# A change to a kernel

A Trainium2 kernel in raw Bass. Each change is traced through the code before it is run; then its result is given, and at the end why.

## The inputs

From the reference program:

~~~python
kernel_name = 'mk_prb_d1_jaxref_r8_3587d5'
~~~

The reference program's inputs, by name, type and shape:

~~~text
L0_attn_x: float32 [8, 1024, 128]
L0_attn_Wq: float32 [6, 128, 128]
L0_attn_bq: float32 [6, 128]
L0_attn_Wk: float32 [6, 128, 128]
L0_attn_bk: float32 [6, 128]
L0_attn_Wv: float32 [6, 128, 128]
L0_attn_bv: float32 [6, 128]
L0_attn_Wo: float32 [6, 128, 128]
L0_attn_bo: float32 [6, 128]
L0_attn_omega: float32 [6, 8, 8]
L0_attn_g1: float32 [6, 128]
L0_attn_be1: float32 [6, 128]
L0_attn_W1: float32 [6, 128, 512]
L0_attn_bf1: float32 [6, 512]
L0_attn_W2: float32 [6, 512, 128]
L0_attn_bf2: float32 [6, 128]
L0_attn_g2: float32 [6, 128]
L0_attn_be2: float32 [6, 128]
L0_ffn_weight_q: int8 [128, 128]
L0_ffn_weight_scale: float32 [128]
L0_ffn_bias: float32 [128]
~~~

## The kernel

This version passes the check below.

~~~python
import concourse.bass as bass
from concourse import mybir
from contextlib import ExitStack
F32 = mybir.dt.float32
BF16 = mybir.dt.bfloat16
I8 = mybir.dt.int8
I32 = mybir.dt.int32
ALU = mybir.AluOpType
ACT = mybir.ActivationFunctionType
AX_X = mybir.AxisListType.X
P = 128
L = 6
H = 16
D = 8
M = 8
FE = 2 * M
NG = 2
CH = 4
T = CH * P
HC = P // 2
NH = 2 * CH
NB = 16
U = L * NB
FIRST_DUE = 38
D1 = D + 1
FF = 512
FB = FF // P
LN_EPS = 1e-5
ATT_EPS = 1e-6
Q_EPS = 1e-6
HEAD_SCALE = D ** -0.25
SQ_SCALE = (0.5 * D ** -0.5) ** 0.5
ROUND = 12582912.0
C_ID = 0
C_CAUSAL = C_ID + P
C_STATE = C_CAUSAL + HC
C_OM = C_STATE + 4 * 2 * D1
C_SQ = C_OM + 32
C_EVEN = C_SQ + 32
C_ODD = C_EVEN + 1
C_EPS = C_ODD + 1
C_POW = C_EPS + CH
C_ALL = C_POW + CH
V_BK, V_BQ, V_G1, V_BE1, V_G2, V_BE2, V_BF1 = 0, 1, 2, 3, 4, 5, 6
V_OM = V_BF1 + FB
NV = V_OM + M
R_BV, R_G1, R_BE1, R_BF2, R_G2, R_BE2, R_BON = range(7)
NR = 7
W_Q, W_K, W_V, W_O, W_1, W_2 = 0, P, 2 * P, 3 * P, 4 * P, 4 * P + FF
W_ALL = 4 * P + 2 * FF
LOADS = 4
def build(nc, x, Wq, Wk, Wv, Wo, W1, W2, vectors, rows, bo_first, be2_last, wq_t, wscale, bias, const, out):
    x_v = x.rearrange("b (k n p) d -> (b k) p n d", n=CH, p=P)
    out_v = out.rearrange("b (k n p) d -> (b k) p n d", n=CH, p=P)
    W2_v = W2.rearrange("l (f p) n -> l p f n", p=P)
    with ExitStack() as ctx:
        def sb(name, shape, dt=F32):
            return ctx.enter_context(nc.sbuf_tensor(name, shape, dt))
        def sem(name):
            return ctx.enter_context(nc.semaphore(name))
        cst = sb("cst", [P, C_ALL])
        w = sb("w", [P, 2, W_ALL])
        r = sb("r", [P, 2, NR, P])
        bo0 = sb("bo0", [P, P])
        q_rows = sb("q_rows", [P, 3, P])
        vec = sb("vec", [P, L, NV])
        b_sq = sb("b_sq", [P, L, 2])
        om = sb("om", [P, L, 32])
        wi8 = sb("wi8", [P, P // 4], I32)
        wi = sb("wi", [P, P], BF16)
        x_tok = sb("x_tok", [P, NB, T])
        x_dim = sb("x_dim", [P, NB, T])
        xin = sb("xin", [P, 2, T])
        z0 = sb("z0", [P, T])
        qk = sb("qk", [P, 2, T])
        sq = sb("sq", [P, 2, T])
        pairs = sb("pairs", [P, 4, T])
        qf = sb("qf", [P, 2, NG, T])
        kf = sb("kf", [P, NG, T])
        qm = sb("qm", [P, NG, 2, T])
        ktok = sb("ktok", [P, NG, T])
        vbd = sb("vbd", [P, 2, CH, H, 2 * D1])
        pw = sb("pw", [P, 2, 4, T])
        cum = sb("cum", [P, 2, NH, 4 * D1])
        st = sb("st", [P, NH, NG, 8 * D1])
        rden = sb("rden", [P, 2, 2, 2 * H])
        a_tok = sb("a_tok", [P, 2, 2, P])
        a_dim = sb("a_dim", [P, T])
        t1 = sb("t1", [P, T])
        t2 = sb("t2", [P, T])
        stats = sb("stats", [P, 4, CH, 6])
        mv = sb("mv", [P, 4, CH, 2])
        vep = sb("vep", [P, 4, CH])
        rstd = sb("rstd", [P, 4, CH])
        spare = sb("spare", [P, 1])
        warm = sb("warm", [P, 1])
        z1 = sb("z1", [P, T])
        z2 = sb("z2", [P, T])
        h1 = sb("h1", [P, 2, T])
        h1_dim = sb("h1_dim", [P, T])
        relu = sb("relu", [P, FB, T])
        xe = sb("xe", [P, T])
        ze = sb("ze", [P, T])
        qe = sb("qe", [P, 2, T])
        amax = sb("amax", [P, 3, CH])
        qT = sb("qT", [P, T], BF16)
        acc = qe[:, 1, :]
        res = sb("res", [P, 2, T])
        back = xin
        X = ctx.enter_context(nc.psum_tensor("X", [P, 4, 512], F32))
        B = ctx.enter_context(nc.psum_tensor("B", [P, 512], F32))
        G = [ctx.enter_context(nc.psum_tensor(f"G{i}", [P, 512], F32)) for i in range(3)]
        ident = cst[:, C_ID:C_ID + P]
        names = """table_loaded vec_loaded const_loaded q_rows_summed heads_loaded weights_loaded rows_summed om_ready bsq_ready warmed vbd_set cum_set
            x_loaded0 x_loaded1 stats0 mv0 vep0 rstd0 z0_ready z0_transposed x0_dim x0_tok
            projected operands_ready paired0 paired1 logits_ready features_ready q_masked v_projected v_stored
            k_transposed ktok_stored scores_ready pw_ready kv_ready state_added state_ready
            attended den_ready rden_ready att_ready att_transposed adim_stored
            o_projected t1_ready stats1 mv1 vep1 rstd1 z1_ready z1_transposed h1_scaled h1_ready h1_dim_ready
            hidden_ready relu_ready ff_down t2_ready stats2 mv2 vep2 rstd2 z2_ready z2_transposed
            x_scaled x_stored xdim_stored
            xe_loaded e_stats e_mv e_vep e_rstd ze_ready amax_ready e_scale e_inverse e_scaled e_rounded e_ready
            e_transposed qT_ready e_product e_rescaled x_shifted e_summed e_stored0 e_stored1 back_loaded0 back_loaded1 out_stored wi_ready""".split()
        s = {n: sem(n) for n in names}
        class Clock:
            def __init__(self, eng):
                self.eng = eng
            def wait(self, name, u, per, k):
                if u >= 0:
                    self.eng.wait_ge(s[name], per * u + k)
            def wait_state(self, u, k):
                if u >= 0:
                    self.eng.wait_ge(s["state_added"], (2 * NH - 1) * (u // 2) + NH * (u % 2) + k)
        def state_adds(u):
            return NH - u % 2
        class Step:
            def __init__(self, i):
                def unit(lag, end=U):
                    return i + lag if 0 <= i + lag < end else None
                self.i = i
                self.pre, self.x, self.p = unit(4, NB), unit(3, NB), unit(2)
                self.f, self.a, self.b, self.c = unit(1), unit(0), unit(-1), unit(-2)
                self.d = unit(-3, U - NB)
                self.more = self.c is not None and self.c < U - NB
            def quant(self, k):
                e, off = divmod(self.i - 2 - k, 5)
                return e if off == 0 and 0 <= e < NB else None
        steps = [Step(i) for i in range(-4, U + 2)]
        due = FIRST_DUE
        for g in steps[2:]:
            if g.i > 0:
                due += 17 - 9 * (g.x is not None) - 18 * (g.quant(4) is not None) + 9 * (g.d is None)
            products = [u for u in (g.b, g.b, g.b, g.b, g.p, g.p) if u is not None]
            extra = min(max(due // 4, 0), 3 * len(products))
            due -= 4 * extra
            g.pieces = [1] * 6
            for k in range(6):
                if (g.b if k < 4 else g.p) is not None:
                    g.pieces[k] = 4 if extra >= 3 * len(products) else 2 if extra else 1
                    extra -= g.pieces[k] - 1
                    products.pop()
        freed = {"wo": ("t1_ready", 1, 1), "k": ("operands_ready", 4, 2), "q": ("operands_ready", 4, 4), "kv": ("state_added", 0, 0),
                 "ff": ("t2_ready", 1, 1), "v": ("v_stored", 2, 2), "kt0": ("ktok_stored", 2, 1),
                 "kt1": ("ktok_stored", 2, 2), "z1": ("h1_dim_ready", 1, 1), "h0": ("relu_ready", 4, 1),
                 "h1": ("relu_ready", 4, 2), "h2": ("relu_ready", 4, 3), "h3": ("relu_ready", 4, 4),
                 "z2": ("xdim_stored", 1, 1), "x0": ("x0_dim", 1, 1), "att": ("adim_stored", 1, 1),
                 "eT": ("qT_ready", 1, 1), "e": ("e_rescaled", 1, 1)}
        bank_of, tenant_before = {}, {}
        ring = []
        for g in steps:
            for what, u in (("wo", g.b), ("ff", g.c), ("k", g.p), ("z2", g.d), ("eT", g.quant(4)), ("kt0", g.f), ("kt1", g.f),
                            ("z1", g.b), ("q", g.p), ("v", g.f), ("h0", g.b), ("h1", g.b), ("e", g.quant(4)), ("h2", g.b),
                            ("kv", g.f), ("h3", g.b), ("x0", g.x), ("att", g.a)):
                if u is not None:
                    bank_of[what, u] = G[len(ring) % 3]
                    tenant_before[what, u] = ring[-3] if len(ring) > 2 else None
                    ring.append((what, u))
        block = ctx.enter_context(nc.Block())
        @block.sync
        def _(sp):
            ck = Clock(sp)
            def load_x(b):
                sp.dma_start(xin[:, b % 2, :].rearrange("p (n d) -> p n d", n=CH), x_v[b, :, :, :])\
                    .then_inc(s[f"x_loaded{b % 2}"], 16)
            def load_heads(l):
                i = l % 2
                sp.dma_start(w[:, i, W_K:W_K + P], Wk[l, :, :]).then_inc(s["heads_loaded"], 16)
                sp.dma_start(w[:, i, W_Q:W_Q + P], Wq[l, :, :]).then_inc(s["heads_loaded"], 16)
                sp.dma_start(w[:, i, W_V:W_V + P], Wv[l, :, :]).then_inc(s["heads_loaded"], 16)
            def load_layer(l):
                i = l % 2
                sp.dma_start(r[:, i, :, :].rearrange("p a b -> p (a b)"), rows[l, :, :].to_broadcast([P, NR * P]))\
                    .then_inc(s["weights_loaded"], 16)
                sp.dma_start(w[:, i, W_O:W_O + P], Wo[l, :, :]).then_inc(s["weights_loaded"], 16)
                sp.dma_start(w[:, i, W_1:W_1 + FF], W1[l, :, :]).then_inc(s["weights_loaded"], 16)
                sp.dma_start(w[:, i, W_2:W_2 + FF].rearrange("p (f n) -> p f n", f=FB), W2_v[l, :, :, :])\
                    .then_inc(s["weights_loaded"], 16)
            def blocks(t):
                return t.rearrange("p (n d) -> p n d", n=CH)
            def store_result(c):
                b = c - (U - NB)
                ck.wait("x_stored", c, 1, 1)
                ck.wait(f"back_loaded{b % 2}", b // 2, 16, 16)
                sp.dma_start(out_v[b, :, :, :], blocks(x_tok[:, b, :])).then_inc(s["out_stored"], 16)
            load_x(0)
            sp.dma_start(cst[:, :], const).then_inc(s["table_loaded"], 16)
            sp.dma_start(vec[:, :, :], vectors.rearrange("l p v -> p l v")).then_inc(s["vec_loaded"], 16)
            load_heads(0)
            load_x(1)
            sp.dma_start(bo0[:, :], bo_first.to_broadcast([P, P])).then_inc(s["const_loaded"], 16)
            load_layer(0)
            sp.dma_start(wi8[:, :], wq_t).then_inc(s["const_loaded"], 16)
            sp.dma_start(q_rows[:, 0, :], wscale.unsqueeze(0).to_broadcast([P, P])).then_inc(s["const_loaded"], 16)
            sp.dma_start(q_rows[:, 1, :], bias.unsqueeze(0).to_broadcast([P, P])).then_inc(s["const_loaded"], 16)
            sp.dma_start(q_rows[:, 2, :], be2_last.to_broadcast([P, P])).then_inc(s["const_loaded"], 16)
            for g in steps:
                if g.pre is not None and g.pre + 1 < NB and g.pre >= 1:
                    ck.wait("z0_ready", g.pre - 1, 1, 1)
                    load_x(g.pre + 1)
                if g.i == 0:
                    load_heads(1)
                    load_layer(1)
                if g.c is not None and g.c % NB == 0 and NB <= g.c < U - NB:
                    l = g.c // NB
                    ck.wait("ff_down", g.c - 1, 1, 1)
                    ck.wait("x_stored", g.c - 1, 1, 1)
                    sp.wait_ge(s["weights_loaded"], 16 * LOADS * (l + 1))
                    load_heads(l + 1)
                    load_layer(l + 1)
                e = g.quant(0)
                if e is not None:
                    ck.wait("ze_ready", e - 1, 1, 1)
                    ck.wait("x_shifted", e - 1, 1, 1)
                    sp.dma_start(blocks(xe[:, :]), x_v[e, :, :, :]).then_inc(s["xe_loaded"], 16)
                e = g.quant(6)
                if e is not None:
                    ck.wait("e_summed", e, 1, 1)
                    sp.dma_start(out_v[e, :, :, :], blocks(res[:, e % 2, :])).then_inc(s[f"e_stored{e % 2}"], 16)
                if g.b is not None and g.b >= U - NB:
                    b = g.b - (U - NB)
                    ck.wait(f"e_stored{b % 2}", b // 2, 16, 16)
                    if b >= 2:
                        ck.wait("x_stored", g.b - 2, 1, 1)
                    sp.dma_start(blocks(back[:, b % 2, :]), out_v[b, :, :, :]).then_inc(s[f"back_loaded{b % 2}"], 16)
                if g.i - 3 >= U - NB:
                    store_result(g.i - 3)
                if g.p is not None:
                    ck.wait("logits_ready", g.p - 1, 4, 4)
                    for j in range(2):
                        if j == 1 and g.b is not None:
                            ck.wait("hidden_ready", g.b, 4, 1)
                        for term in range(2):
                            src = (qk, sq)[term]
                            ck.wait("operands_ready", g.p, 4, 2 * j + term + 1)
                            for i in range(NG):
                                row = 32 * (2 * j + i) + 16 * term
                                if 2 * j + term > 0:
                                    ck.wait(f"paired{i}", g.p, 64, 32 * j + 16 * term)
                                sp.dma_start(pairs[row:row + 16, :, :], src[HC * i:HC * (i + 1), j, :])\
                                    .then_inc(s[f"paired{i}"], 16)
            store_result(U - 1)
            sp.wait_ge(s["e_stored0"], 8 * NB)
            sp.wait_ge(s["e_stored1"], 8 * NB)
            sp.wait_ge(s["out_stored"], 16 * NB)
        @block.tensor
        def _(pe):
            ck = Clock(pe)
            mm = pe.matmul
            pe.wait_ge(s["table_loaded"], 16)
            def bank(what, u):
                before = tenant_before[what, u]
                if before is not None and before[0] == "kv":
                    ck.wait_state(before[1], state_adds(before[1]))
                elif before is not None:
                    name, per, k = freed[before[0]]
                    ck.wait(name, before[1], per, k)
                return bank_of[what, u]
            def weights(u, at, n=P):
                return w[:, u // NB % 2, at:at + n]
            def wide(to, coef, src, pieces):
                n = T // pieces
                for k in range(pieces):
                    last = mm(to[:, k * n:(k + 1) * n], coef, src[:, k * n:(k + 1) * n], start=True, stop=True)
                return last
            def project(f, j, pieces):
                if f % NB == 0 and j == 0:
                    pe.wait_ge(s["heads_loaded"], 48 * (f // NB + 1))
                if j == 0:
                    if f < NB:
                        ck.wait("x0_dim", f, 1, 1)
                    else:
                        ck.wait("xdim_stored", f - NB, 1, 1)
                wide(bank("kq"[j], f), weights(f, (W_K, W_Q)[j]), x_dim[:, f % NB, :], pieces).then_inc(s["projected"], 1)
            def logits(f):
                if f == 0:
                    pe.wait_ge(s["om_ready"], L + 1)
                ck.wait("pw_ready", f - 1, 8, 8)
                for row in range(4):
                    rows4 = slice(32 * row, 32 * row + 32)
                    ck.wait(f"paired{row % 2}", f, 64, 32 * (row // 2) + 32)
                    for c in range(4):
                        last = mm(X[32 * c:32 * c + 32, row, :], om[rows4, f // NB, :], pairs[rows4, c, :], start=True, stop=True,
                                  tile_position=(32 * row, 32 * c))
                    last.then_inc(s["logits_ready"], 1)
            def values_in(f):
                to = bank("v", f)
                for n in range(CH):
                    last = mm(to[:, n * P:(n + 1) * P], x_dim[:, f % NB, n * P:(n + 1) * P], weights(f, W_V),
                              start=True, stop=True)
                last.then_inc(s["v_projected"], 1)
            def transpose_keys(f, g):
                ck.wait("features_ready", f, 4, g + 1)
                to = bank(("kt0", "kt1")[g], f)
                for n in range(CH):
                    last = pe.transpose(to[:, n * P:(n + 1) * P], kf[:, g, n * P:(n + 1) * P], ident)
                last.then_inc(s["k_transposed"], 1)
            def scores(a, m):
                if m == 0:
                    ck.wait("features_ready", a, 4, 4)
                    ck.wait("q_masked", a, 4, 4)
                for row in range(4):
                    if m:
                        ck.wait("pw_ready", a, 8, row + 1)
                rows4 = [slice(32 * row, 32 * row + 32) for row in range(4)]
                for np_ in range(2):
                    n = 2 * m + np_
                    for g in range(NG):
                        for row in range(4):
                            for h in range(2):
                                tok = slice(n * P + HC * h, n * P + HC * (h + 1))
                                at = 256 * np_ + P * g
                                last = mm(X[HC * h:HC * (h + 1), row, at:at + P].rearrange("p (v t) -> p v t", v=2),
                                          kf[rows4[row], g, tok], qm[rows4[row], g, :, tok], start=True, stop=True,
                                          tile_position=(32 * row, HC * h))
                            if np_ == 1 and g == 1:
                                last.then_inc(s["scores_ready"], 1)
            def keys_values(f):
                ck.wait("ktok_stored", f, 2, 2)
                ck.wait("v_stored", f, 2, 2)
                to = bank("kv", f)
                for n in range(CH):
                    for g in range(NG):
                        for t in range(4):
                            head = 8 * g + 2 * t
                            at = (n * NG + g) * 4 * D1
                            last = mm(to[32 * t:32 * t + 32, at:at + 4 * D1], ktok[:, g, n * P + 32 * t:n * P + 32 * t + 32],
                                      vbd[:, f % 2, n, head:head + 2, :], start=True, stop=True, tile_position=(0, 32 * t))
                last.then_inc(s["kv_ready"], 1)
            def attend_states(a, m):
                if m == 0:
                    ck.wait("state_ready", a, 1, 1)
                    ck.wait("att_ready", a - 1, 2, 2)
                else:
                    ck.wait("att_ready", a, 2, 1)
                for cp in range(2):
                    for g in range(NG):
                        for t in range(4):
                            n, i = 2 * m + t // 2, t % 2
                            tok = n * P + HC * cp + 32 * i
                            at = (cp * H + 8 * g) * D1
                            mm(B[32 * t:32 * t + 32, at:at + 8 * D1], qf[:, a % 2, g, tok:tok + 32],
                               st[:, 2 * n + cp, g, :], start=(cp == 0 and g == 0), stop=False,
                               tile_position=(0, 32 * t), skip_group_check=True)
            def attend_values(a, m):
                ck.wait("pw_ready", a, 8, 4 * m + 4)
                for head in range(H):
                    g, row, e = head // 8, head % 8 // 2, head % 2
                    for t in range(4):
                        np_, i = t // 2, t % 2
                        at = 256 * np_ + P * g + HC * e + 32 * i
                        last = mm(B[32 * t:32 * t + 32, 0:2 * H * D1].rearrange("p (c h k) -> p c h k", c=2, h=H)[:, :, head, :],
                                  pw[:, m, row, at:at + 32], vbd[:, a % 2, 2 * m + np_, head, :].rearrange("p (c k) -> p c k", c=2),
                                  start=False, stop=(head == H - 1), tile_position=(0, 32 * t), skip_group_check=True)
                last.then_inc(s["attended"], 1)
            def transpose_att(a):
                ck.wait("att_ready", a, 2, 2)
                to = bank("att", a)[:, :].rearrange("p (m n c i) -> p m n c i", m=2, n=2, c=2)
                for m in range(2):
                    for cp in range(2):
                        last = pe.transpose(to[:, m, :, cp, :], a_tok[:, m, cp, :], ident)
                last.then_inc(s["att_transposed"], 1)
            def project_out(b):
                ck.wait("adim_stored", b, 1, 1)
                if b % NB == 0:
                    pe.wait_ge(s["weights_loaded"], 16 * LOADS * (b // NB + 1))
                to = bank("wo", b)
                for n in range(CH):
                    last = mm(to[:, n * P:(n + 1) * P], a_dim[:, n * P:(n + 1) * P], weights(b, W_O), start=True, stop=True)
                last.then_inc(s["o_projected"], 1)
            def transpose_z(what, u, z, ready, done):
                ck.wait(ready, u, 1, 1)
                to = bank(what, u)
                for n in range(CH):
                    last = pe.transpose(to[:, n * P:(n + 1) * P], z[:, n * P:(n + 1) * P], ident)
                last.then_inc(s[done], 1)
            def hidden(b, k, pieces):
                if k == 0:
                    ck.wait("h1_dim_ready", b, 1, 1)
                wide(bank(("h0", "h1", "h2", "h3")[k], b), weights(b, W_1 + k * P), h1_dim[:, :], pieces).then_inc(s["hidden_ready"], 1)
            def feed_down(c, half):
                if half == 0:
                    ck.wait("relu_ready", c, 4, 4)
                    bank("ff", c)
                to = bank_of["ff", c]
                for n in (2 * half, 2 * half + 1):
                    for k in range(FB):
                        last = mm(to[:, n * P:(n + 1) * P], relu[:, k, n * P:(n + 1) * P], weights(c, W_2 + k * P),
                                  start=(k == 0), stop=(k == FB - 1))
                if half == 1:
                    last.then_inc(s["ff_down"], 1)
            def transpose_quantised(e):
                ck.wait("e_ready", e, 1, 1)
                to = bank("eT", e)
                for n in range(CH):
                    last = pe.transpose(to[:, n * P:(n + 1) * P], qe[:, 0, n * P:(n + 1) * P], ident)
                last.then_inc(s["e_transposed"], 1)
            def multiply_quantised(e):
                ck.wait("qT_ready", e, 1, 1)
                if e == 0:
                    pe.wait_ge(s["wi_ready"], 1)
                to = bank("e", e)
                for n in range(CH):
                    last = mm(to[:, n * P:(n + 1) * P], qT[:, n * P:(n + 1) * P], wi[:, :], start=True, stop=True)
                last.then_inc(s["e_product"], 1)
            for g in steps:
                e = g.quant(4)
                if g.a is not None:
                    scores(g.a, 0)
                if g.b is not None:
                    project_out(g.b)
                if g.c is not None:
                    feed_down(g.c, 0)
                if g.a is not None:
                    scores(g.a, 1)
                if g.c is not None:
                    feed_down(g.c, 1)
                if g.p is not None:
                    project(g.p, 0, g.pieces[4])
                if g.d is not None:
                    transpose_z("z2", g.d, z2, "z2_ready", "z2_transposed")
                if g.f is not None:
                    logits(g.f)
                if g.a is not None:
                    attend_states(g.a, 0)
                    attend_values(g.a, 0)
                if e is not None:
                    transpose_quantised(e)
                if g.f is not None:
                    transpose_keys(g.f, 0)
                    transpose_keys(g.f, 1)
                if g.b is not None:
                    transpose_z("z1", g.b, z1, "z1_ready", "z1_transposed")
                if g.p is not None:
                    project(g.p, 1, g.pieces[5])
                if g.a is not None:
                    attend_states(g.a, 1)
                if g.f is not None:
                    values_in(g.f)
                if g.b is not None:
                    hidden(g.b, 0, g.pieces[0])
                    hidden(g.b, 1, g.pieces[1])
                if g.a is not None:
                    attend_values(g.a, 1)
                if e is not None:
                    multiply_quantised(e)
                if g.b is not None:
                    hidden(g.b, 2, g.pieces[2])
                if g.f is not None:
                    keys_values(g.f)
                if g.b is not None:
                    hidden(g.b, 3, g.pieces[3])
                if g.x is not None:
                    transpose_z("x0", g.x, z0, "z0_ready", "z0_transposed")
                if g.a is not None:
                    transpose_att(g.a)
        @block.scalar
        def _(act):
            ck = Clock(act)
            act.wait_ge(s["table_loaded"], 16)
            act.activation(warm[:, :], cst[:, 0:1], ACT.Copy).then_inc(s["warmed"], 1)
            def operand(f, j, term):
                l = f // NB
                if f == 0 and j == 0 and term == 0:
                    act.wait_ge(s["vec_loaded"], 16)
                    act.wait_ge(s["bsq_ready"], 1)
                ck.wait("projected", f, 2, j + 1)
                for i in range(NG):
                    ck.wait(f"paired{i}", f - 1, 64, 32 * j + 16 * term + 16)
                from_bank = bank_of["kq"[j], f][:, :]
                if term == 0:
                    act.activation(qk[:, j, :], from_bank, ACT.Identity, bias=vec[:, l, V_BK + j:V_BK + j + 1])\
                        .then_inc(s["operands_ready"], 1)
                else:
                    act.activation(sq[:, j, :], from_bank, ACT.Square, bias=b_sq[:, l, j:j + 1], scale=SQ_SCALE)\
                        .then_inc(s["operands_ready"], 1)
            def features(f, i):
                dst = kf[:, i, :] if i < NG else qf[:, f % 2, i - NG, :]
                ck.wait("logits_ready", f, 4, i + 1)
                ck.wait("attended", f - 2, 2, 2)
                act.activation(dst, X[:, i, :], ACT.Exp).then_inc(s["features_ready"], 1)
            def mask_queries(f, g):
                ck.wait("features_ready", f, 4, g + 3)
                ck.wait("scores_ready", f - 1, 8, 8)
                for e in range(2):
                    act.activation(qm[:, g, e, :], qf[:, f % 2, g, :], ACT.Copy, scale=cst[:, C_EVEN + e:C_EVEN + e + 1])\
                        .then_inc(s["q_masked"], 1)
            def store_keys(f, g):
                ck.wait("k_transposed", f, 2, g + 1)
                ck.wait("kv_ready", f - 1, 1, 1)
                act.activation(ktok[:, g, :], bank_of[("kt0", "kt1")[g], f][:, :], ACT.Copy).then_inc(s["ktok_stored"], 1)
            def hide(b, k):
                ck.wait("hidden_ready", b, 4, k + 1)
                act.activation(relu[:, k, :], bank_of[("h0", "h1", "h2", "h3")[k], b][:, :], ACT.Relu,
                               bias=vec[:, b // NB, V_BF1 + k:V_BF1 + k + 1]).then_inc(s["relu_ready"], 1)
            for g in steps:
                e = g.quant(4)
                if g.p is not None:
                    operand(g.p, 0, 0)
                    operand(g.p, 0, 1)
                if g.d is not None:
                    l = g.d // NB
                    ck.wait("z2_transposed", g.d, 1, 1)
                    ck.wait("v_projected", g.d, 1, 1)
                    act.activation(x_dim[:, g.d % NB, :], bank_of["z2", g.d][:, :], ACT.Identity, bias=vec[:, l, V_BE2:V_BE2 + 1],
                                   scale=vec[:, l, V_G2:V_G2 + 1]).then_inc(s["xdim_stored"], 1)
                if g.f is not None:
                    for i in range(4):
                        features(g.f, i)
                if e is not None:
                    ck.wait("e_transposed", e, 1, 1)
                    ck.wait("e_product", e - 1, 1, 1)
                    act.activation(qT[:, :], bank_of["eT", e][:, :], ACT.Copy).then_inc(s["qT_ready"], 1)
                if g.f is not None:
                    store_keys(g.f, 0)
                    store_keys(g.f, 1)
                if g.b is not None:
                    l = g.b // NB
                    ck.wait("z1_transposed", g.b, 1, 1)
                    ck.wait("hidden_ready", g.b - 1, 4, 4)
                    act.activation(h1_dim[:, :], bank_of["z1", g.b][:, :], ACT.Identity, bias=vec[:, l, V_BE1:V_BE1 + 1],
                                   scale=vec[:, l, V_G1:V_G1 + 1]).then_inc(s["h1_dim_ready"], 1)
                if g.p is not None:
                    operand(g.p, 1, 0)
                    operand(g.p, 1, 1)
                if g.f is not None:
                    mask_queries(g.f, 0)
                if g.b is not None:
                    ck.wait("ff_down", g.b - 1, 1, 1)
                    hide(g.b, 0)
                    hide(g.b, 1)
                if g.f is not None:
                    mask_queries(g.f, 1)
                if g.b is not None:
                    hide(g.b, 2)
                    hide(g.b, 3)
                if g.x is not None:
                    ck.wait("z0_transposed", g.x, 1, 1)
                    act.activation(x_dim[:, g.x, :], bank_of["x0", g.x][:, :], ACT.Copy).then_inc(s["x0_dim"], 1)
                if g.a is not None:
                    ck.wait("att_transposed", g.a, 1, 1)
                    ck.wait("o_projected", g.a - 1, 1, 1)
                    act.activation(a_dim[:, :], bank_of["att", g.a][:, :], ACT.Copy).then_inc(s["adim_stored"], 1)
        @block.vector
        def _(dve):
            v = nc.vector
            ck = Clock(dve)
            v.memset(vbd[:, :, :, :, :].rearrange("p a n h k -> p (a n h k)"), 0.0).then_inc(s["vbd_set"], 1)
            v.memset(cum[:, 0, 0, :], 0.0).then_inc(s["cum_set"], 1)
            def norm_stats(src, i, wait_stats, s_stats, s_mv):
                for n in range(CH):
                    v.bn_stats(stats[:, i, n, :], src[:, n * P:(n + 1) * P]).then_inc(s[s_stats], 1)
                wait_stats()
                v.memset(spare[:, :], 0.0)
                for n in range(CH):
                    v.bn_aggr(mv[:, i, n, :], stats[:, i, n, :]).then_inc(s[s_mv], 1)
            def normalise(dst, src, i, signal):
                for n in range(CH):
                    last = v.tensor_scalar(dst[:, n * P:(n + 1) * P], src[:, n * P:(n + 1) * P], mv[:, i, n, 0:1],
                                           rstd[:, i, n:n + 1], ALU.subtract, ALU.mult)
                last.then_inc(s[signal], 1)
            def mask_scores(a, m):
                ck.wait("attended", a - 1, 2, m + 1)
                for row in range(4):
                    ck.wait("scores_ready", a, 8, 4 * m + row + 1)
                    v.tensor_tensor(pw[:, m, row, :].rearrange("p (a t) -> p a t", a=8),
                                    X[:, row, :].rearrange("p (a t) -> p a t", a=8),
                                    cst[:, C_CAUSAL:C_CAUSAL + HC].unsqueeze(1).to_broadcast([P, 8, HC]), ALU.mult)\
                        .then_inc(s["pw_ready"], 1)
            def add_states(a):
                ck.wait("kv_ready", a, 1, 1)
                if a == 0:
                    dve.wait_ge(s["cum_set"], 1)
                kv = bank_of["kv", a]
                for c in range(state_adds(a)):
                    ck.wait_state(a, c)
                    dst = cum[:, a % 2, c + 1, :] if c < NH - 1 else cum[:, 1, 0, :]
                    at = (c // 2) * NG * 4 * D1 + (c % 2) * D1
                    term = kv[:, at:at + NG * 4 * D1].rearrange("p (k e) -> p k e", e=2 * D1)[:, :, 0:D1] if c % 2 == 0 else \
                        kv[:, at - D1:at - D1 + NG * 4 * D1].rearrange("p (k e) -> p k e", e=2 * D1)[:, :, D1:2 * D1]
                    v.tensor_tensor(dst.rearrange("p (k e) -> p k e", e=D1), cum[:, a % 2, c, :].rearrange("p (k e) -> p k e", e=D1),
                                    term, ALU.add).then_inc(s["state_added"], 1)
            def spread_states(a):
                ck.wait_state(a, state_adds(a))
                ck.wait("attended", a - 1, 2, 2)
                src = cum[:, a % 2, :, :].rearrange("p c (g k) -> p (c g) k", g=NG)
                v.tensor_tensor(st[:, :, :, :].rearrange("p c g (t k) -> p (c g) t k", t=4),
                                src.unsqueeze(2).to_broadcast([P, NH * NG, 4, 2 * D1]),
                                cst[:, C_STATE:C_STATE + 8 * D1].rearrange("p (t k) -> p t k", t=4).unsqueeze(1)
                                .to_broadcast([P, NH * NG, 4, 2 * D1]), ALU.mult).then_inc(s["state_ready"], 1)
            def divide(a, m):
                ck.wait("attended", a, 2, m + 1)
                acc = B[:, 0:2 * H * D1].rearrange("p (h k) -> p h k", k=D1)
                v.tensor_scalar(rden[:, m, 0, :], acc[:, :, D], ATT_EPS, None, ALU.add).then_inc(s["den_ready"], 1)
                ck.wait("den_ready", a, 2, m + 1)
                v.reciprocal(rden[:, m, 1, :], rden[:, m, 0, :]).then_inc(s["rden_ready"], 1)
                ck.wait("rden_ready", a, 2, m + 1)
                ck.wait("att_transposed", a - 1, 1, 1)
                v.tensor_tensor(a_tok[:, m, :, :].rearrange("p c (h k) -> p (c h) k", k=D), acc[:, :, 0:D],
                                rden[:, m, 1, :].unsqueeze(2).to_broadcast([P, 2 * H, D]), ALU.mult).then_inc(s["att_ready"], 1)
            def add_rest(b):
                ck.wait("o_projected", b, 1, 1)
                ck.wait("z1_ready", b - 1, 1, 1)
                if b < NB:
                    ck.wait("x0_tok", b, 1, 1)
                else:
                    ck.wait("x_stored", b - NB, 1, 1)
                v.tensor_tensor(t1[:, :], bank_of["wo", b][:, :], x_tok[:, b % NB, :], ALU.add).then_inc(s["t1_ready"], 1)
            def add_hidden(c):
                ck.wait("ff_down", c, 1, 1)
                ck.wait("h1_ready", c, 1, 1)
                ck.wait("z2_ready", c - 1, 1, 1)
                v.tensor_tensor(t2[:, :], bank_of["ff", c][:, :], h1[:, c % 2, :], ALU.add).then_inc(s["t2_ready"], 1)
            def store_values(f):
                ck.wait("v_projected", f, 1, 1)
                ck.wait("attended", f - 2, 2, 2)
                if f % NB == 0:
                    dve.wait_ge(s["weights_loaded"], 16 * LOADS * (f // NB + 1))
                    dve.wait_ge(s["vbd_set"], 3)
                for c in range(2):
                    part = slice(HC * c, HC * (c + 1))
                    v.tensor_tensor(vbd[part, f % 2, :, :, c * D1:c * D1 + D],
                                    bank_of["v", f][part, :].rearrange("p (n h k) -> p n h k", n=CH, h=H),
                                    r[part, f // NB % 2, R_BV, :].rearrange("p (h k) -> p h k", h=H).unsqueeze(1)
                                    .to_broadcast([HC, CH, H, D]), ALU.add).then_inc(s["v_stored"], 1)
            def quantise_scale(e):
                ck.wait("ze_ready", e, 1, 1)
                v.tensor_reduce(amax[:, 0, :], ze[:, :].rearrange("p (n d) -> p n d", n=CH), AX_X, ALU.max,
                                apply_absolute_value=True).then_inc(s["amax_ready"], 1)
                ck.wait("amax_ready", e, 1, 1)
                v.tensor_scalar(amax[:, 1, :], amax[:, 0, :], Q_EPS, 1.0 / 127.0, ALU.max, ALU.mult).then_inc(s["e_scale"], 1)
                ck.wait("e_scale", e, 1, 1)
                v.reciprocal(amax[:, 2, :], amax[:, 1, :]).then_inc(s["e_inverse"], 1)
                ck.wait("e_inverse", e, 1, 1)
                for n in range(CH):
                    last = v.tensor_scalar(qe[:, 0, n * P:(n + 1) * P], ze[:, n * P:(n + 1) * P], amax[:, 2, n:n + 1], ROUND,
                                           ALU.mult, ALU.add)
                last.then_inc(s["e_scaled"], 1)
            def quantise_round(e):
                ck.wait("e_scaled", e, 1, 1)
                ck.wait("e_summed", e - 1, 1, 1)
                v.tensor_scalar(qe[:, 1, :], qe[:, 0, :], -ROUND, 127.0, ALU.add, ALU.min).then_inc(s["e_rounded"], 1)
                ck.wait("e_rounded", e, 1, 1)
                v.tensor_scalar(qe[:, 0, :], qe[:, 1, :], -128.0, None, ALU.max).then_inc(s["e_ready"], 1)
            def rescale(e):
                ck.wait("e_product", e, 1, 1)
                ck.wait("e_summed", e - 1, 1, 1)
                for n in range(CH):
                    last = v.scalar_tensor_tensor(acc[:, n * P:(n + 1) * P], bank_of["e", e][:, n * P:(n + 1) * P],
                                                  amax[:, 1, n:n + 1], q_rows[:, 0, :], ALU.mult, ALU.mult)
                last.then_inc(s["e_rescaled"], 1)
            dve.wait_ge(s["x_loaded0"], 16)
            norm_stats(xin[:, 0, :], 0, lambda: ck.wait("stats0", 0, 4, 4), "stats0", "mv0")
            dve.wait_ge(s["table_loaded"], 16)
            dve.wait_ge(s["vec_loaded"], 16)
            v.tensor_scalar(b_sq[:, :, :], vec[:, :, V_BK:V_BK + 2], SQ_SCALE, None, ALU.mult).then_inc(s["bsq_ready"], 1)
            for l in range(L):
                v.tensor_tensor(om[:, l, :].rearrange("p (a m) -> p a m", m=M), cst[:, C_OM:C_OM + 32].rearrange("p (a m) -> p a m", m=M),
                                vec[:, l, V_OM:V_OM + M].unsqueeze(1).to_broadcast([P, 4, M]), ALU.mult).then_inc(s["om_ready"], 1)
            dve.wait_ge(s["om_ready"], L)
            v.tensor_tensor(om[:, :, :], om[:, :, :], cst[:, C_SQ:C_SQ + 32].unsqueeze(1).to_broadcast([P, L, 32]), ALU.add)\
                .then_inc(s["om_ready"], 1)
            dve.wait_ge(s["vbd_set"], 1)
            for c in range(2):
                v.memset(vbd[HC * c:HC * (c + 1), :, :, :, :].rearrange("p a n h k -> p (a n h) k")[:, :, c * D1 + D:c * D1 + D1], 1.0)\
                    .then_inc(s["vbd_set"], 1)
            ck.wait("rstd0", 0, 1, 1)
            normalise(z0, xin[:, 0, :], 0, "z0_ready")
            for g in steps:
                if g.a is not None:
                    mask_scores(g.a, 0)
                if g.b is not None:
                    add_rest(g.b)
                if g.a is not None:
                    spread_states(g.a)
                    mask_scores(g.a, 1)
                if g.b is not None:
                    ck.wait("t1_ready", g.b, 1, 1)
                    norm_stats(t1, 1, lambda: ck.wait("stats1", g.b, 4, 4), "stats1", "mv1")
                if g.c is not None:
                    add_hidden(g.c)
                if g.b is not None:
                    ck.wait("rstd1", g.b, 1, 1)
                    ck.wait("z1_transposed", g.b - 1, 1, 1)
                    ck.wait("h1_scaled", g.b - 1, 1, 1)
                    normalise(z1, t1, 1, "z1_ready")
                if g.a is not None:
                    divide(g.a, 0)
                if g.c is not None:
                    ck.wait("t2_ready", g.c, 1, 1)
                    norm_stats(t2, 2, lambda: ck.wait("stats2", g.c, 4, 4), "stats2", "mv2")
                if g.f is not None:
                    store_values(g.f)
                if g.c is not None:
                    ck.wait("rstd2", g.c, 1, 1)
                    if g.c <= U - NB:
                        ck.wait("z2_transposed", g.c - 1, 1, 1)
                    ck.wait("x_scaled", g.c - 1, 1, 1)
                    normalise(z2, t2, 2, "z2_ready")
                if g.pre is not None and g.pre > 0:
                    dve.wait_ge(s[f"x_loaded{g.pre % 2}"], 16 * (g.pre // 2 + 1))
                    ck.wait("z0_ready", g.pre - 1, 1, 1)
                    norm_stats(xin[:, g.pre % 2, :], 0, lambda: ck.wait("stats0", g.pre, 4, 4), "stats0", "mv0")
                if g.a is not None:
                    divide(g.a, 1)
                e = g.quant(0)
                if e is not None:
                    ck.wait("xe_loaded", e, 16, 16)
                    ck.wait("ze_ready", e - 1, 1, 1)
                    norm_stats(xe, 3, lambda: ck.wait("e_stats", e, 4, 4), "e_stats", "e_mv")
                e = g.quant(2)
                if e is not None:
                    if e == 0:
                        dve.wait_ge(s["const_loaded"], 80)
                        v.tensor_copy(wi[:, :], wi8[:, :].bitcast(I8)).then_inc(s["wi_ready"], 1)
                    quantise_scale(e)
                e = g.quant(3)
                if e is not None:
                    quantise_round(e)
                e = g.quant(4)
                if e is not None:
                    rescale(e)
                if g.f is not None:
                    add_states(g.f)
        @block.gpsimd
        def _(pool):
            g_ = nc.gpsimd
            ck = Clock(pool)
            pool.wait_ge(s["table_loaded"], 16)
            eps4, pow4 = cst[:, C_EPS:C_EPS + CH], cst[:, C_POW:C_POW + CH]
            chunks = [P, CH, P]
            def by_chunk(t):
                return t.rearrange("p (n d) -> p n d", n=CH)
            def inv_std(i, signal_add, signal, wait_added):
                g_.tensor_tensor(vep[:, i, :], mv[:, i, :, 1], eps4, ALU.add).then_inc(s[signal_add], 1)
                wait_added()
                g_.tensor_tensor(rstd[:, i, :], vep[:, i, :], pow4, ALU.pow).then_inc(s[signal], 1)
            def normalise(dst, src, i, signal):
                for n in range(CH):
                    last = g_.tensor_scalar(dst[:, n * P:(n + 1) * P], src[:, n * P:(n + 1) * P], mv[:, i, n, 0:1],
                                            rstd[:, i, n:n + 1], ALU.subtract, ALU.mult)
                last.then_inc(s[signal], 1)
            for g in steps:
                if g.f is not None and g.f % NB == 0:
                    l = g.f // NB
                    pool.wait_ge(s["weights_loaded"], 16 * LOADS * (l + 1))
                    g_.tensor_tensor(r[:, l % 2, R_BE1, :], r[:, l % 2, R_BE1, :], r[:, l % 2, R_BF2, :], ALU.add)\
                        .then_inc(s["rows_summed"], 1)
                    g_.tensor_tensor(r[:, l % 2, R_BE2, :], r[:, l % 2, R_BE2, :], r[:, l % 2, R_BON, :], ALU.add)\
                        .then_inc(s["rows_summed"], 1)
                if g.b is not None:
                    l = g.b // NB
                    ck.wait("mv1", g.b, 4, 4)
                    inv_std(1, "vep1", "rstd1", lambda: ck.wait("vep1", g.b, 1, 1))
                    ck.wait("z1_ready", g.b, 1, 1)
                    pool.wait_ge(s["rows_summed"], 2 * l + 2)
                    ck.wait("t2_ready", g.b - 2, 1, 1)
                    h1_b = by_chunk(h1[:, g.b % 2, :])
                    g_.tensor_tensor(h1_b, by_chunk(z1[:, :]), r[:, l % 2, R_G1, :].unsqueeze(1).to_broadcast(chunks), ALU.mult)\
                        .then_inc(s["h1_scaled"], 1)
                    ck.wait("h1_scaled", g.b, 1, 1)
                    g_.tensor_tensor(h1_b, h1_b, r[:, l % 2, R_BE1, :].unsqueeze(1).to_broadcast(chunks), ALU.add)\
                        .then_inc(s["h1_ready"], 1)
                if g.c is not None:
                    l = g.c // NB
                    ck.wait("mv2", g.c, 4, 4)
                    inv_std(2, "vep2", "rstd2", lambda: ck.wait("vep2", g.c, 1, 1))
                    ck.wait("z2_ready", g.c, 1, 1)
                    ck.wait("t1_ready", g.c, 1, 1)
                    x_c = by_chunk(x_tok[:, g.c % NB, :])
                    g_.tensor_tensor(x_c, by_chunk(z2[:, :]), r[:, l % 2, R_G2, :].unsqueeze(1).to_broadcast(chunks), ALU.mult)\
                        .then_inc(s["x_scaled"], 1)
                    ck.wait("x_scaled", g.c, 1, 1)
                    if g.more:
                        g_.tensor_tensor(x_c, x_c, r[:, l % 2, R_BE2, :].unsqueeze(1).to_broadcast(chunks), ALU.add)\
                            .then_inc(s["x_stored"], 1)
                    else:
                        ck.wait(f"back_loaded{g.c % 2}", (g.c - (U - NB)) // 2, 16, 16)
                        g_.tensor_tensor(x_tok[:, g.c % NB, :], x_tok[:, g.c % NB, :], back[:, g.c % 2, :], ALU.add)\
                            .then_inc(s["x_stored"], 1)
                e = g.quant(1)
                if e is not None:
                    ck.wait("e_mv", e, 4, 4)
                    inv_std(3, "e_vep", "e_rstd", lambda: ck.wait("e_vep", e, 1, 1))
                    ck.wait("e_rstd", e, 1, 1)
                    ck.wait("e_scaled", e - 1, 1, 1)
                    normalise(ze, xe, 3, "ze_ready")
                    if e == 0:
                        g_.tensor_tensor(q_rows[:, 1, :], q_rows[:, 1, :], q_rows[:, 2, :], ALU.add).then_inc(s["q_rows_summed"], 1)
                        pool.wait_ge(s["q_rows_summed"], 1)
                    if e >= 2:
                        ck.wait(f"e_stored{e % 2}", e // 2 - 1, 16, 16)
                    g_.tensor_tensor(by_chunk(res[:, e % 2, :]), by_chunk(xe[:, :]), q_rows[:, 1, :].unsqueeze(1).to_broadcast(chunks),
                                     ALU.add).then_inc(s["x_shifted"], 1)
                e = g.quant(5)
                if e is not None:
                    ck.wait("e_rescaled", e, 1, 1)
                    ck.wait("x_shifted", e, 1, 1)
                    g_.tensor_tensor(res[:, e % 2, :], res[:, e % 2, :], acc[:, :], ALU.add).then_inc(s["e_summed"], 1)
                if g.pre is not None:
                    ck.wait("mv0", g.pre, 4, 4)
                    inv_std(0, "vep0", "rstd0", lambda: ck.wait("vep0", g.pre, 1, 1))
                    if g.pre > 0:
                        ck.wait("rstd0", g.pre, 1, 1)
                        ck.wait("z0_transposed", g.pre - 1, 1, 1)
                        ck.wait("x0_tok", g.pre - 1, 1, 1)
                        normalise(z0, xin[:, g.pre % 2, :], 0, "z0_ready")
                if g.pre is not None:
                    ck.wait("z0_ready", g.pre, 1, 1)
                    if g.pre == 0:
                        pool.wait_ge(s["const_loaded"], 80)
                    g_.tensor_tensor(by_chunk(x_tok[:, g.pre, :]), by_chunk(z0[:, :]), bo0[:, :].unsqueeze(1).to_broadcast(chunks),
                                     ALU.add).then_inc(s["x0_tok"], 1)
def constants(np):
    c = np.zeros((P, C_ALL), np.float32)
    p = np.arange(P)
    c[:, C_ID:C_ID + P] = np.eye(P)
    c[:, C_CAUSAL:C_CAUSAL + HC] = (p[:, None] % HC <= p[None, :HC]) / FE
    head = np.arange(8 * D1) // D1
    c[:, C_STATE:C_STATE + 8 * D1] = (p[:, None] // FE == head[None, :]) / FE
    row, feature = p % 32, np.arange(32)
    same = row[:, None] % 16 // D == feature[None, :] // FE
    sign = np.where(feature % FE < M, 1.0, -1.0)
    c[:, C_OM:C_OM + 32] = same * (row[:, None] < 16) * sign[None, :] * HEAD_SCALE
    c[:, C_SQ:C_SQ + 32] = -1.0 * same * (row[:, None] >= 16)
    c[:, C_EVEN] = p // FE % 2 == 0
    c[:, C_ODD] = p // FE % 2 == 1
    c[:, C_EPS:C_EPS + CH] = LN_EPS
    c[:, C_POW:C_POW + CH] = -0.5
    return c
def kernel(**inputs):
    import numpy as np
    import concourse.bacc as bacc
    from concourse.bass_utils import run_bass_kernel_spmd
    given = {n[8:]: np.asarray(a) for n, a in inputs.items() if n.startswith("L0_attn_")}
    order = np.arange(P).reshape(NG, 4, 16).transpose(0, 2, 1).reshape(P)
    for n in ["Wq", "Wk", "bq", "bk"]:
        given[n] = given[n][..., order]
    arrays = {f"in_{n}": np.ascontiguousarray(given[n]) for n in ["x", "Wq", "Wk", "Wv", "Wo", "W1", "W2"]}
    arrays["in_vectors"] = np.ascontiguousarray(np.concatenate(
        [given[n][:, :, None] for n in ["bk", "bq", "g1", "be1", "g2", "be2"]]
        + [given["bf1"].reshape(L, FB, P).transpose(0, 2, 1), np.tile(given["omega"], (1, H, 1))], axis=2))
    bo_next = np.concatenate([given["bo"][1:], np.zeros_like(given["bo"][:1])])
    arrays["in_rows"] = np.ascontiguousarray(np.concatenate(
        [given[n] for n in ["bv", "g1", "be1", "bf2", "g2", "be2"]] + [bo_next], axis=1)[:, None, :])
    arrays["in_bo_first"] = np.ascontiguousarray(given["bo"][0:1])
    arrays["in_be2_last"] = np.ascontiguousarray(given["be2"][L - 1:L])
    arrays["in_weight_q"] = np.ascontiguousarray(np.asarray(inputs["L0_ffn_weight_q"]).T).view(np.int32)
    arrays["in_weight_scale"] = np.ascontiguousarray(inputs["L0_ffn_weight_scale"])
    arrays["in_bias"] = np.ascontiguousarray(inputs["L0_ffn_bias"])
    arrays["const_table"] = constants(np)
    nc = bacc.Bacc("TRN2", target_bir_lowering=False, num_devices=1)
    args = [nc.dram_tensor(n, a.shape, mybir.dt.from_np(a.dtype), kind="ExternalInput").ap() for n, a in arrays.items()]
    out = nc.dram_tensor("result", arrays["in_x"].shape, F32, kind="ExternalOutput").ap()
    build(nc, *args, out)
    r = run_bass_kernel_spmd(nc, [arrays], core_ids=[0])
    return r.results[0]["result"]
~~~

## The check

Each version is built for the chip and then run in the instruction-level simulator with its race detector on. The run must end, and the outputs must be finite and agree with the reference within bounds. A version can fail by a data race, a semaphore race, a deadlock, NaN or inf, wrong values, a read of memory that it has not written, or a refusal by the build. The simulator fills memory that was never written with NaN and refuses most reads of bytes that still belong to an earlier tile. The race detector takes semaphore waits and drains, with what follows from them, as order. Queue order serves between TensorE's matmuls and transposes, except in the row-tile case below; on another engine it does not order a compute instruction's write after an earlier compute instruction's read, whatever the distance. It also counts as data races, when nothing orders them, two engines on one PSUM bank and 32-partition quadrant, reads included; two matmuls from different row tiles of one tiling mode into one bank and quadrant; and two Pool instructions in which different Q7 cores both read or both write the same 16 partitions, the cores being counted from each operand's start partition. A wait on an engine's compute instruction covers its earlier compute instructions. Most reads of SBUF or PSUM bytes last written under another tensor's name are refused, padding included.

## Change 1, to the kernel above

~~~diff
--- before.py
+++ after.py
@@ -254,7 +254,10 @@
                             ck.wait("operands_ready", g.p, 4, 2 * j + term + 1)
                             for i in range(NG):
                                 row = 32 * (2 * j + i) + 16 * term
-                                if 2 * j + term > 0:
+                                if j == 0 and term == 1:
+                                    if g.a is not None and i == 0:
+                                        ck.wait("attended", g.a, 2, 1)
+                                elif j == 1:
                                     ck.wait(f"paired{i}", g.p, 64, 32 * j + 16 * term)
                                 sp.dma_start(pairs[row:row + 16, :, :], src[HC * i:HC * (i + 1), j, :])\
                                     .then_inc(s[f"paired{i}"], 16)
~~~

### Trace

1. There is one hunk, in the SP loop that builds `pairs`.
   - Before: every transfer except `j=0, term=0` waited for `paired{i}` at `64*p + 32*j + 16*term`.
   - After: the `j=0, term=1` transfers drop that wait. With `i == 0` and `g.a` present they wait for `attended` at `2*a + 1` instead.
   - The `j == 1` waits keep their values. Touched: `paired0`, `paired1`, `attended`, `pairs`, `qk`, `sq`. No shape or index moves.

2. Can the new wait deadlock? Take a middle trip, p=20, f=19, a=18. SP stops before `term=1` until `attended` reaches 37, raised by `attend_values(18, 0)`.
   - On PE it follows `scores`, `project_out(17)`, `feed_down(16)`, `project(20, 0)`, `transpose_z("z2", ...)` and `logits(19)`.
   - `logits(19)` needs `paired{i}` up to 64*19+64, whose transfers were issued in the previous step.
   - The loads of x, weights, `xe` and `back` for this step stand before the pairs on SP.
   - ACT's `operand(20, 0, *)` waits only for `paired` of unit 19.
   - DVE's masks and `spread_states(18)` need scores and earlier states.
   - No dependence leads back to the held transfers. In the last trip with p, p=95 and a=93, the chain has the same form. No cycle appears.

3. Do the destinations collide? For i=0, `term=0` writes rows 0:16 and `term=1` rows 16:32; for i=1, rows 32:48 and 48:64. They are disjoint, and the sources are `qk[:, 0]` and `sq[:, 0]`. Reuse of `pairs` from unit p-1 is held by `logits_ready` at 4*(p-1)+4. Both transfers in flight touch no common bytes.

4. What does `attended` say about the `term=0` transfer of the same p? PE reaches `attend_values(p-2, 0)` after `logits(p-1)`, which covers the pairs of unit p-1. Nothing there waits for the pairs of unit p. The new wait delays `term=1` but gives no completion of `term=0`. When `g.a` is None (steps -2 and -1, p=0 and 1) there is no wait at all beyond `operands_ready`.

5. Which waits read `paired{i}`, and are they still definite?
   - SP, `j == 1`, `term=0`: 64p+32. Exactly two transfers are issued by then, 32 increments, so the value needs both.
   - SP, `j == 1`, `term=1`: 64p+48, with the third transfer alone outstanding. Definite.
   - PE `logits`: 32 and 64 within the unit. The first requires both `j=0` transfers, the second all four.
   - ACT `operand(f, 0, 1)`: 64(f-1)+32. Definite.
   - ACT `operand(f, 0, 0)`: 64(f-1)+16. This value lies between the two transfers now in flight.

6. Run it for f=1. In step -2, SP issues `term=0` for unit 0 after `operands_ready` 1, then `term=1` after `operands_ready` 2. Each adds 16 to `paired0`, with no wait between. ACT waits for `paired0 >= 16` and then writes `qk[:, 0, :]`. Eight increments of each transfer can make 16 while `term=0` is still reading. The Trainium skill's DMA page says this of two transfers in flight sharing one semaphore: early engine completions of the later one fill the count, and issue order on one queue does not order completion.

7. Could ACT already know by another path that both transfers are done? It also waits for `projected` 3, from `project(1, 0)`.
   - PE there waits for `x0_dim` 2 and `heads_loaded`. `x0_dim` of unit 1 comes from `z0`, with no link to the pairs.
   - The bank of `k` is not freed by anything that waits for `paired` of unit 0.
   - `logits(0)` follows `project(1, 0)` on PE, and ACT meets `features(0)` only after `operand(1, 0, 1)`.
   No path closes it. A middle trip such as f=21 is alike: `logits(20)` follows `project(21, 0)`, and the `attended` wait of unit 20 covered only the pairs of 19.

8. Weighing: deadlock, overlap in `pairs` and the waits at 32, 48 and 64 close. The ACT wait at 64(f-1)+16 does not: increments from two unordered transfers can meet it, on `paired0` and `paired1`. The overwrite of `qk[:, 0]` against a still-reading transfer is the data side of the same fault, behind that ambiguous wait. The forecast is a semaphore race, with a data race as the nearest alternative.

Verdict before the run: it fails with a semaphore race (chance of passing: 6 in 100).

### Result

The version failed with a semaphore race.

~~~text
SemaphoreRace: Activation (I-37650) waits for semaphore $124 paired0 >= 16, which can be met by SP (I-73) (incremented it to 16) and also by SP (I-73) (incremented it to 16), SP (I-76) (incremented it to 32), SP (I-80) (incremented it to 48): on hardware the wait may pass after either.
~~~

## Trying a fix

Steps 5 and 6 found this: the message's Activation wait for `paired0 >= 16` is `operand(1, 0, 0)`, waiting at 64(f-1)+16. I-73 and I-76 are likely unit 0's two `j=0` transfers for `i=0`. The repair must count both; `paired1` shares the slip.

~~~diff
--- before.py
+++ after.py
@@ -489,5 +489,5 @@
                 ck.wait("projected", f, 2, j + 1)
                 for i in range(NG):
-                    ck.wait(f"paired{i}", f - 1, 64, 32 * j + 16 * term + 16)
+                    ck.wait(f"paired{i}", f - 1, 64, max(32, 32 * j + 16 * term + 16))
                 from_bank = bank_of["kq"[j], f][:, :]
                 if term == 0:
~~~

Both `j=0` operands now wait for 64(f-1)+32, the full count of both transfers; SP issues the third only after its own wait for that value. The values 48 and 64 stay. The risk is a deadlock from the earlier demand, but unit f-1's transfers are held by `attended` of unit f-3, which needs no operand of f. Overlap in `pairs` stays excluded by `logits_ready`. A pass is likely. Chance of passing: 94 in 100.

The patched version passed the check.

The run confirms that waiting for 32 of the unit's 64 increments removes the reported race and that no deadlock or further race shows; the patched version was not run on a chip. The patch cures the fault. It gives up the overlap of ACT's `qk[:, 0, :]` write with the previous unit's `sq[:, 0]` transfers. A semaphore for each term would keep it, so a wait that counts both transfers is not the only repair. The identities of I-73 and I-76 remain inferred.

## Why change 1 failed

The rule comes from the Trainium skill's DMA page: a partial count does not tell which of two transfers in flight on one semaphore has landed. Before the change, SP issued `term=1` only after the `term=0` transfer had given its full count, so ACT's first threshold proved that the `qk` transfer had ended. A chip could also be harmed: `pairs` could take `qk` data of the next unit (not run).

The trace in hindsight. Steps 5 and 6 decided it, and step 7 looked for a covering path and found none.

Two side claims are false.
- Step 2, "waits only for `paired` of unit 19": `operand(20, 0, *)` also waits for `projected` 41.
- Step 7, "PE there waits for `x0_dim` 2 and `heads_loaded`": at f=1 the `heads_loaded` wait is skipped, since `f % NB` is 1.

Neither touches the finding. The patched version keeps the `attended` wait, which supports step 2's reading that it makes no cycle.

To carry over. When a wait between two DMAs that share a semaphore is removed, recheck every consumer that waits for less than the total of both. Unless the waiter already knows by another path that the transfers it counts are done, such a wait is definite only when each increment that it does not count is ordered after the wait, or after the increments that it counts.
